# Pacing of indirect DMA issue on the GpSimd queue in the routed feed-forward kernel

A Trainium2 kernel in raw Bass, reviewed for correctness before it was run.

## The reference

~~~python
import numpy as np
import jax
import jax.numpy as jnp
def _softmax(x, axis=-1):
    return jax.nn.softmax(x, axis=axis)
def _gelu(x):
    return jax.nn.gelu(x, approximate=True)
def _silu(x):
    return jax.nn.silu(x)
def _sigmoid(x):
    return jax.nn.sigmoid(x)
def _layernorm(x, axis=-1, eps=1e-05):
    m = jnp.mean(x, axis=axis, keepdims=True)
    v = jnp.var(x, axis=axis, keepdims=True)
    return (x - m) / jnp.sqrt(v + eps)
def _scatter_add(tgt, idx, src, axis=0):
    return tgt.at[idx].add(src)
def _segment_sum(src, seg, n):
    return jax.ops.segment_sum(src, seg, n)
kernel_name = 'mk_adaln_ffn_d1_seqx_r2_b56b73'
def setup_inputs(seed: int=0):
    np.random.seed(seed)
    _w = jnp.asarray
    def _rec_inputs():
        import jax
        import jax.numpy as jnp
        _rk = jax.random.key(seed)
        x = -0.0003929 + 0.9999 * jax.random.normal(jax.random.fold_in(_rk, 1), (16, 512, 512), jnp.float32)
        _lenS = 512 - jax.random.randint(jax.random.fold_in(_rk, 7), (16,), 0, max(1, 512 // 4) + 1, jnp.int32)
        _lenS2 = 512 - jax.random.randint(jax.random.fold_in(_rk, 8), (16,), 0, max(1, 512 // 4) + 1, jnp.int32)
        fside_Bx1x1024x16_0 = 0.00222621 + 0.99962 * jax.random.normal(jax.random.fold_in(_rk, 11), (16, 1, 512, 16), jnp.float32)
        cond_1024 = -0.00745576 + 0.997402 * jax.random.normal(jax.random.fold_in(_rk, 12), (16, 512), jnp.float32)
        return (x, fside_Bx1x1024x16_0, cond_1024)
    x, fside_Bx1x1024x16_0, cond_1024 = _rec_inputs()
    def _L0_cond_setup():
        import jax, jax.numpy as jnp
        import numpy as np
        B, F_, IN, OUT, R = (32, 256, 512, 512, 16)
        key = jax.random.key(seed)
        ks = jax.random.split(key, 6)
        x = jax.random.normal(ks[0], (B, F_, IN), dtype=jnp.float32)
        u = jax.random.normal(ks[1], (B, 1, OUT, R), dtype=jnp.float32)
        v = jax.random.normal(ks[2], (B, 1, IN, R), dtype=jnp.float32)
        b = jax.random.normal(ks[3], (B, 1, OUT), dtype=jnp.float32)
        lim = 1.0 / np.sqrt(IN)
        W = jax.random.uniform(ks[4], (OUT, IN), minval=-lim, maxval=lim, dtype=jnp.float32)
        fc_bias = jax.random.uniform(ks[5], (OUT,), minval=-lim, maxval=lim, dtype=jnp.float32)
        return {'x': x, 'u': u, 'v': v, 'b': b, 'W': W, 'fc_bias': fc_bias}
    _L0_cond_all = _L0_cond_setup()
    _L0_cond_in = {k: v for k, v in _L0_cond_all.items() if k in ('W', 'fc_bias')}
    del _L0_cond_all
    def _L0_ffn_setup():
        import jax, jax.numpy as jnp
        import numpy as np
        N_BLOCKS = 16
        BLOCK = 128
        TOP_K = N_BLOCKS // 4
        key = jax.random.key(seed)
        ks = jax.random.split(key, 7)
        D, H = (512, 2048)
        s = lambda k, shape, scale: jax.random.normal(k, shape, dtype=jnp.float32) * scale
        return {'x': s(ks[0], (4, 2048, D), 1.0), 'w_router': s(ks[1], (D, N_BLOCKS), 0.03), 'b_router': s(ks[2], (N_BLOCKS,), 0.01), 'w1': s(ks[3], (H, D), 0.03), 'b1': s(ks[4], (H,), 0.01), 'w2': s(ks[5], (D, H), 0.03), 'b2': s(ks[6], (D,), 0.01)}
    _L0_ffn_all = _L0_ffn_setup()
    _L0_ffn_in = {k: v for k, v in _L0_ffn_all.items() if k in ('w_router', 'b_router', 'w1', 'b1', 'w2', 'b2')}
    del _L0_ffn_all
    return {'x': x, 'fside_Bx1x1024x16_0': fside_Bx1x1024x16_0, 'cond_1024': cond_1024, 'L0_cond_W': _L0_cond_in['W'], 'L0_cond_fc_bias': _L0_cond_in['fc_bias'], 'L0_ffn_w_router': _L0_ffn_in['w_router'], 'L0_ffn_b_router': _L0_ffn_in['b_router'], 'L0_ffn_w1': _L0_ffn_in['w1'], 'L0_ffn_b1': _L0_ffn_in['b1'], 'L0_ffn_w2': _L0_ffn_in['w2'], 'L0_ffn_b2': _L0_ffn_in['b2']}
def reference(x, fside_Bx1x1024x16_0, cond_1024, L0_cond_W, L0_cond_fc_bias, L0_ffn_w_router, L0_ffn_b_router, L0_ffn_w1, L0_ffn_b1, L0_ffn_w2, L0_ffn_b2):
    import jax
    import jax.numpy as jnp
    def _L0_cond_ref(x, u, v, b, W, fc_bias):
        import jax, jax.numpy as jnp
        import numpy as np
        B, F_, IN, OUT, R = (32, 256, 512, 512, 16)
        inch = x.shape[-1]
        r = v.shape[-1]
        z1 = jnp.einsum('bfi,bir->bfr', x, v[:, 0]) / inch
        z = jnp.einsum('bfr,bor->bfo', z1, u[:, 0]) / r
        y = jnp.einsum('bfi,oi->bfo', x, W) + fc_bias + z + b
        return jax.nn.gelu(y, approximate=False)
    def _L0_ffn_ref(x, w_router, b_router, w1, b1, w2, b2):
        import jax, jax.numpy as jnp
        import numpy as np
        N_BLOCKS = 16
        BLOCK = 128
        TOP_K = N_BLOCKS // 4
        orig_shape = x.shape
        D = orig_shape[-1]
        xf = x.reshape(-1, D)
        prob = jax.nn.softmax(xf @ w_router + b_router, axis=-1)
        _, idx = jax.lax.top_k(prob, TOP_K)
        mask = (idx[:, :, None] == jnp.arange(N_BLOCKS)[None, None, :]).any(axis=1)
        mask = mask.astype(x.dtype)
        w1b = w1.reshape(N_BLOCKS, BLOCK, D)
        b1b = b1.reshape(N_BLOCKS, BLOCK)
        w2b = jnp.transpose(w2.reshape(D, N_BLOCKS, BLOCK), (1, 2, 0))
        h = jax.nn.relu(jnp.einsum('nd,ebd->neb', xf, w1b) + b1b[None])
        y = jnp.einsum('neb,ebd,ne->nd', h, w2b, mask)
        y = y + b2[None, :]
        return y.reshape(orig_shape)
    x = x + _L0_ffn_ref(_L0_cond_ref(x, fside_Bx1x1024x16_0, fside_Bx1x1024x16_0, cond_1024[:, None, :], L0_cond_W, L0_cond_fc_bias), L0_ffn_w_router, L0_ffn_b_router, L0_ffn_w1, L0_ffn_b1, L0_ffn_w2, L0_ffn_b2)
    return x
_drawn_inputs = setup_inputs
def setup_inputs(seed=0):
    import zlib
    import numpy as np
    out = dict(_drawn_inputs(seed))
    spreads = {}
    factors = {'L0_ffn_b1': 8.0, 'L0_ffn_b2': 5.677}
    for name, (base, spread) in spreads.items():
        noise = np.random.default_rng([zlib.crc32(name.encode()), seed]).standard_normal(out[name].shape)
        drawn = base * np.exp(spread * noise) if base else spread * noise
        out[name] = jnp.asarray(drawn.astype(out[name].dtype))
    for name, factor in factors.items():
        out[name] = (out[name] * factor).astype(out[name].dtype)
    return out
~~~

## The kernel before

This version passed the check below.

Parts that the change does not touch are left out, as marked.

~~~python
from contextlib import ExitStack
import concourse.bass as bass
from concourse import mybir
P = 128
NB = 16
NTOK = 512
D = 512
NE = 16
KC = D // P
TOPK = 4
ROWS = NB * NTOK
TILE = 512
FULL = (ROWS * TOPK - NE * (TILE - 1) + TILE - 1) // TILE
HALF = TILE // 2
HALVES = (ROWS * TOPK - FULL * TILE + NE * (HALF - 1)) // HALF
NTILE = FULL + (HALVES + 1) // 2
SLOTS = 4 * NB
LAG = 28
RING = 12
LRING = RING * TILE
LREG = LRING + TILE // 2
W = D + 16
RANK = 16
SUM = 256
NSUM = ROWS // SUM
ZP = 6 * RANK
ZB = ZP + 2
WARM = 48
PRE = 46
LATE = 36
MORE = 39, 43, 55
EARLY = 12
AHEAD = EARLY + 8
ALU = mybir.AluOpType
ACT = mybir.ActivationFunctionType
AX = mybir.AxisListType
# ... lines 37 to 40 left out
LOWRANK_SCALE = 1.0 / (512 * 16)
HI, LO = 0, 1
# ... lines 43 to 65 left out
RESULT_BUFFER = result_buffers()
# ... lines 67 to 85 left out
TURN_BATCH, TURN_TILE, TAKEN = turn_counts()
# ... lines 87 to 90 left out
def adaln_ffn(nc, xT, xrow, fvT, fuT, cond, fc, wT, wrT, br, w1T, b1T, w2T, b2R, outT):
    with ExitStack() as ctx:
        def sb(name, shape, dt):
            return ctx.enter_context(nc.sbuf_tensor(name, shape, dt))
        def sem(name):
            return ctx.enter_context(nc.semaphore(name))
        xg = nc.dram_tensor("xg", (LREG * NE, W), F32, kind="Internal").ap()
        yt = nc.dram_tensor("yt", (ROWS * TOPK, D), F32, kind="Internal").ap()
        table = nc.dram_tensor("table", (P, 8), I32, kind="Internal").ap()
        gbd = nc.dram_tensor("gbd", (NB, D), F32, kind="Internal").ap()
# ... lines 101 to 156 left out
        lay = [ctx.enter_context(nc.psum_tensor(f"lay{c}", [P, 512], F32)) for c in range(2)]
        trn = [ctx.enter_context(nc.psum_tensor(f"trn{c}", [P, 512], F32)) for c in range(2)]
        hid = ctx.enter_context(nc.psum_tensor("hid", [P, 512], F32))
        rps = ctx.enter_context(nc.psum_tensor("rps", [P, 512], F32))
        yps = [ctx.enter_context(nc.psum_tensor(f"yps{c}", [P, 512], F32)) for c in range(2)]
# ... lines 162 to 194 left out
        s_yin = [sem(f"s_yin_{n}") for n in range(len(yin))]
        s_xr = [sem(f"s_xr_{n}") for n in range(len(xin))]
        s_out = [sem(f"s_out_{n}") for n in range(4)]
        s_last = [sem(f"s_last_{n}") for n in range(2)]
        s_gr = [sem(f"s_gr_{n}") for n in range(2)]
        g_z, g_id, g_up, g_tok, g_k, g_s, g_pace = (
            sem(n) for n in ("g_z", "g_id", "g_up", "g_tok", "g_k", "g_s", "g_pace"))
        p_z, p_w, p_r, p_lt, p_rk, p_cnt, p_pos, p_tn, p_f1, p_y = (
            sem(n) for n in ("p_z", "p_w", "p_r", "p_lt", "p_rk", "p_cnt", "p_pos", "p_tn", "p_f1", "p_y"))
        a_wh, a_xh, a_v, a_u, a_z, a_gel, a_exp, a_tn, a_hv, a_hh, a_w1, a_w2, a_p2, a_one, a_y = (
            sem(n) for n in ("a_wh", "a_xh", "a_v", "a_u", "a_z", "a_gel", "a_exp", "a_tn", "a_hv", "a_hh",
                             "a_w1", "a_w2", "a_p2", "a_one", "a_y"))
        v_c, v_gb, v_wl, v_xl, v_v, v_u, v_z, v_tn, v_id, v_lg, v_k, v_sub, v_keep, v_ms = (
            sem(n) for n in ("v_c", "v_gb", "v_wl", "v_xl", "v_v", "v_u", "v_z", "v_tn", "v_id", "v_lg",
                             "v_k", "v_sub", "v_keep", "v_ms"))
        v_sv, v_macc, v_ix, v_ta, v_tb, v_hl, v_w1, v_w2, v_p2, v_y, v_one, v_cnt, v_sum = (
            sem(n) for n in ("v_sv", "v_macc", "v_ix", "v_ta", "v_tb", "v_hl", "v_w1", "v_w2", "v_p2", "v_y", "v_one", "v_cnt", "v_sum"))
        block = ctx.enter_context(nc.Block())
        @block.sync
        def _(sp):
            def load_x(s):
                if s >= 4:
                    sp.wait_ge(v_xl, s - 3 if s < 6 else s - 1)
                sp.dma_start(stx[:, x_buffer(s), :], xT[s]).then_inc(s_x[x_buffer(s)], 16)
            def load_v(b):
                if b > 0:
                    sp.wait_ge(v_v, b)
                sp.dma_start(fv[:, :, :], fvT[b]).then_inc(s_fv, 16)
            def load_u(b):
                if b > 0:
                    sp.wait_ge(v_u, b)
                if b > 1:
                    sp.wait_ge(p_lt, b - 1)
                sp.dma_start(fu[0:ZP, :], fuT[b]).then_inc(s_fu, 16)
                sp.dma_start(fu[ZP:ZB, :], gbd[b:b + 1, :].broadcast_to([2, D])).then_inc(s_fu, 16)
            load_v(0)
            for s in range(4):
                load_x(s)
            for k in range(KC):
                sp.dma_start(wst[:, k, :], wT[k]).then_inc(s_w[k], 16)
            sp.dma_start(fu[0:ZP, :], fuT[0]).then_inc(s_fu, 16)
            load_v(1)
            sp.wait_ge(s_gb, 16)
            sp.dma_start(fu[ZP:ZB, :], gbd[0:1, :].broadcast_to([2, D])).then_inc(s_fu, 16)
            load_x(4)
            load_x(5)
            sp.wait_ge(v_c, 2)
            for dst, src in ((brc[0:NE, :], br), (wrz[:, :, 0:NE], wrT), (b1c[:, :], b1T)):
                sp.dma_start(dst, src).then_inc(s_br, 16)
            sp.wait_ge(g_z, 5)
            sp.dma_start(table, tzero[:, :, :].rearrange("p h f -> p (h f)")).then_inc(s_t0, 16)
            r = [sp.alloc_register(f"r_sp{n}") for n in range(4)]
            def load_tile(j):
                b = unlocked_by(j)
                if j >= FULL:
                    sp.wait_ge(s_tb, 16 * (NB + 2))
                    b = NB - 1
                else:
                    sp.wait_ge(s_tb, 16 * (b + 1))
                n, size = (experts(j), HALF) if j >= FULL else (1, TILE)
                at = []
                for h in range(n):
                    sp.reg_load(r[2 * (j % 2) + h], table[j:j + 1, 4 * h + 1:4 * h + 2])
                    at.append(sp.snap(r[2 * (j % 2) + h], min_val=0, max_val=LREG * NE - size))
                for i in range(b + 1):
                    if i + 3 > b or i == 5:
                        for q in range(4):
                            sp.wait_ge(s_sc[row_buffer(i)][q], rows_sent(i))
                if j >= FULL:
                    sp.wait_ge(s_pad, 16 * NE)
                if j < 2:
                    sp.wait_ge(v_wl, KC)
                else:
                    sp.wait_ge(p_tn, TURN_TILE[j - 2, 3] + 1)
                    sp.wait_ge(v_id, j - 1)
                    sp.wait_ge(v_w1, per_half(j - 2))
                for h in range(n):
                    sp.dma_start(gr[:, j % 2, size // P * h:size // P * (h + 1), :], xg[bass.DynSlice(at[h], size), :].rearrange(
                        "(p c) d -> p c d", p=P)).then_inc(s_gr[j % 2], 16)
                sp.dma_start(tabi[:, j % 2, :, :].rearrange("p h f -> p (h f)"),
                             table[j:j + 1, :].broadcast_to([P, 8])).then_inc(s_gr[j % 2], 16)
            def load_sum(i):
                n = len(xin)
                if i >= n:
                    sp.wait_ge(v_sum, 2 * (i - n) + 2)
                sp.dma_start(xin[i % n], xrow[i * SUM:(i + 1) * SUM, :].rearrange(
                    "(p h) d -> p h d", p=P)).then_inc(s_xr[i % n], 16)
            def load_parts(i):
                sp.dma_start(yin[i % len(yin)], yt[i * SUM * TOPK:(i + 1) * SUM * TOPK, :].rearrange(
                    "(p r) d -> p r d", p=P)).then_inc(s_yin[i % len(yin)], 16)
            for s in range(LAG + NTILE):
                b, q = divmod(s, 4)
                j = s - LAG
                if s + 6 < SLOTS:
                    load_x(s + 6)
                if q == 2 and b + 1 < NB:
                    load_u(b + 1)
                if q == 2 and b + 2 < NB:
                    load_v(b + 2)
                if 2 <= s < 2 + NE:
                    sp.dma_start(w1f[:, s - 2, :], w1T[s - 2]).then_inc(s_ws, 16)
                    sp.dma_start(w2f[:, s - 2, :], w2T[s - 2]).then_inc(s_ws, 16)
                if LAG <= s < LAG + 3 * NE and (s - LAG) % 3 == 0:
                    e = (s - LAG) // 3
                    sp.dma_start(xg[e * LREG:e * LREG + HALF, :],
                                 xrow.rearrange("r d -> (r d)")[0:HALF * W].rearrange("(r d) -> r d", d=W)
                                 ).then_inc(s_pad, 16)
                if 0 <= j + 2 < NTILE:
                    load_tile(j + 2)
                if s == SLOTS + 16:
                    sp.wait_ge(p_tn, TURN_BATCH[SLOTS - 1] + 1)
                    sp.wait_ge(v_ix, NB)
                    sp.wait_ge(v_p2, NE)
                    sp.wait_ge(v_w2, PRE)
                    sp.wait_ge(p_lt, NB)
                    sp.wait_ge(v_u, NB)
                    sp.dma_start(b2f[:, :], b2R).then_inc(s_b2, 16)
                if s == SLOTS + 16 + 8:
                    for n in (3, 4):
                        sp.wait_ge(s_y[n], results_sent(max(i for i in range(NTILE) if result_buffer(i) == n)))
                if SLOTS + 16 <= s < SLOTS + 16 + EARLY:
                    load_sum(s - SLOTS - 16)
            for n, j in enumerate((NTILE - 2, NTILE - 1)):
                sp.wait_ge(p_tn, TURN_TILE[j, chunks(j) - 1] + 1)
                sp.wait_ge(v_id, j + 1)
                for m in range(2):
                    load_sum(EARLY + 2 * n + m)
            sp.wait_ge(v_w1, per_half(NTILE - 1))
            for i in range(EARLY + 4, len(xin)):
                load_sum(i)
            sp.wait_ge(p_y, 4 * NTILE - 4 + chunks(NTILE - 1))
            for j in range(NTILE - 3, NTILE):
                sp.wait_ge(s_y[result_buffer(j)], results_sent(j))
            def load_last(h):
                sp.dma_start(yin[(NSUM - 1) % len(yin)][:, 4 * h:4 * h + 4, :],
                             yt[(NSUM - 1) * SUM * TOPK:NSUM * SUM * TOPK, :].rearrange(
                                 "(p r) d -> p r d", p=P)[:, 4 * h:4 * h + 4, :]).then_inc(s_last[h], 16)
            for i in range(len(yin)):
                load_parts(i)
            for i in range(NSUM - 1):
                sp.wait_ge(v_sum, 2 * i + 2)
                if i + len(yin) < NSUM - 1:
                    load_parts(i + len(yin))
                elif i + len(yin) == NSUM - 1:
                    for h in range(2):
                        load_last(h)
                sp.dma_start(outT[i * SUM:(i + 1) * SUM, :].rearrange("(p h) d -> p h d", p=P),
                             ys[:, i // 2 % 2, i % 2 * 2:i % 2 * 2 + 2, :]).then_inc(s_out[i % 4], 16)
                if i + len(xin) < NSUM:
                    load_sum(i + len(xin))
            i = NSUM - 1
            for h in range(2):
                sp.wait_ge(v_sum, 2 * i + 2 * h + 2)
                sp.dma_start(outT[i * SUM:(i + 1) * SUM, :].rearrange("(p h) d -> p h d", p=P)[:, h, :],
                             ys[:, i // 2 % 2, i % 2 * 2 + h, :]).then_inc(s_last[h], 16)
            for h in range(2):
                sp.wait_ge(s_last[h], 32)
            for n in range(4):
                sp.wait_ge(s_out[n], 16 * ((NSUM - 1 - n + 3) // 4))
        @block.gpsimd
        def _(pool):
            pool.memset(idf[:, :], 0.0).then_inc(g_z, 1)
            pool.memset(upper[:, :], 0.0).then_inc(g_z, 1)
            pool.memset(base[:, :], 0.0).then_inc(g_z, 1)
            pool.memset(tzero[:, :, 0:2], 0).then_inc(g_z, 1)
            pool.memset(tzero[:, :, 2:4], HALF).then_inc(g_z, 1)
            pool.wait_ge(g_z, 5)
            pool.affine_select(out=idf[:, :], in_=idf[:, :], compare_op=ALU.not_equal, fill=1.0, base=0,
                               pattern=[[-1, P]], channel_multiplier=1).then_inc(g_id, 1)
            pool.affine_select(out=upper[:, :], in_=upper[:, :], compare_op=ALU.is_ge, fill=1.0, base=0,
                               pattern=[[-1, P]], channel_multiplier=1).then_inc(g_up, 1)
            for p, each, first in ((0, LRING, 0), (32, HALF, HALF), (64, 0, 1)):
                pool.wait_ge(g_up, 1 + p // 32)
                pool.iota(base[p:p + 1, :], [[each, NE]], base=first, channel_multiplier=0,
                          allow_small_or_imprecise_dtypes=True).then_inc(g_up, 1)
            pool.wait_ge(g_up, 4)
            pool.iota(tokid[:, :], [[TOPK * P, SLOTS]], base=0, channel_multiplier=TOPK).then_inc(g_tok, 1)
            pool.iota(thr[:, :], [[TILE, NE]], base=TILE, channel_multiplier=0,
                      allow_small_or_imprecise_dtypes=True).then_inc(g_k, 1)
            pool.iota(spare[:, :], [[0, 1]], base=96, channel_multiplier=1,
                      allow_small_or_imprecise_dtypes=True).then_inc(g_k, 1)
            pool.iota(ebase[:, :], [[0, 1]], base=HALF, channel_multiplier=LREG,
                      allow_small_or_imprecise_dtypes=True).then_inc(g_k, 1)
            pool.iota(tval[:, :, 0], [[0, 2]], base=0, channel_multiplier=1).then_inc(g_k, 1)
            pool.memset(tval[:, :, 1:4], 0).then_inc(g_k, 1)
            pool.iota(twice[:, :], [[0, 1]], base=2 * 96, channel_multiplier=2,
                      allow_small_or_imprecise_dtypes=True).then_inc(g_k, 1)
            pool.iota(hoff[:, :], [[HALF, 2]], base=0, channel_multiplier=0,
                      allow_small_or_imprecise_dtypes=True).then_inc(g_k, 1)
            pool.iota(lim[:, :], [[LREG, NE]], base=LREG, channel_multiplier=0,
                      allow_small_or_imprecise_dtypes=True).then_inc(g_k, 1)
            pool.iota(order[:, :], [[1, 2]], base=0, channel_multiplier=2).then_inc(g_k, 1)
            pool.memset(sumk[:, :], 0.0).then_inc(g_s, 1)
            for k in range(KC):
                pool.wait_ge(g_s, k + 1)
                pool.affine_select(out=sumk[:, :], in_=sumk[:, :], compare_op=ALU.not_equal, fill=1.0, base=-2 * NE * k,
                                   pattern=[[-1, NE]], channel_multiplier=1).then_inc(g_s, 1)
            paced = [0]
            def rest():
                pool.memset(pace[:, :], 0.0).then_inc(g_pace, 1)
                paced[0] += 1
                pool.wait_ge(g_pace, paced[0])
            def place_rows(b, q):
                pool.wait_ge(v_ix, b + 1)
                j = 4 * (b - RING + 3) - 1
                if j >= 0:
                    pool.wait_ge(s_gr[j % 2], 32 * (j // 2 + 1))
                    pool.wait_ge(s_gr[1 - j % 2], 32 * ((j - 1) // 2 + 1))
                for k in range(TOPK):
                    pool.indirect_dma_start(
                        out=xg, out_offset=bass.IndirectOffsetOnAxis(ap=ix[:, row_buffer(b), q, k:k + 1], axis=0),
                        in_=grows[row_buffer(b)][:, q, :], in_offset=None).then_inc(s_sc[row_buffer(b)][q], 16)
                    rest()
            def place_tiles(n):
                pool.wait_ge(v_tb, n + 1)
                if n == 0:
                    pool.wait_ge(s_t0, 16)
                else:
                    pool.wait_ge(s_tb, 16 * n)
                if n < NB:
                    pool.indirect_dma_start(out=table, out_offset=bass.IndirectOffsetOnAxis(ap=tpos[:, 0:1], axis=0),
                                            in_=tval[:, :, :].rearrange("e h f -> e (h f)"),
                                            in_offset=None).then_inc(s_tb, 16)
                    return
                for h in range(2):
                    pool.indirect_dma_start(out=table.rearrange("r (h f) -> (r h) f", h=2),
                                            out_offset=bass.IndirectOffsetOnAxis(ap=thalf[:, h:h + 1], axis=0),
                                            in_=tval[:, h, :], in_offset=None).then_inc(s_tb, 16)
            def send(j, c):
                if c % 2 == 0:
                    pool.wait_ge(a_y, 2 * j + c // 2 + 1)
                else:
                    pool.wait_ge(v_y, 2 * j + c // 2 + 1)
                pool.indirect_dma_start(
                    out=yt, out_offset=bass.IndirectOffsetOnAxis(ap=ids[:, j % 8, c:c + 1], axis=0),
                    in_=yss[result_buffer(j)][:, c, :], in_offset=None, bounds_check=ROWS * TOPK - 1,
                    oob_is_err=False).then_inc(s_y[result_buffer(j)], 16)
                rest()
            for s in range(LAG + NTILE + 2):
                b, q = divmod(s, 4)
                j = s - LAG - 2
                first = s <= LAG + 2 or SLOTS + 3 <= s
                if 0 <= s - 7 < SLOTS and first:
                    place_rows((s - 7) // 4, (s - 7) % 4)
                if 0 <= j < NTILE:
                    for c in range(chunks(j)):
                        send(j, c)
                if 0 <= s - 7 < SLOTS and not first:
                    place_rows((s - 7) // 4, (s - 7) % 4)
                if q == 0 and 2 <= b <= NB:
                    place_tiles(b - 2)
                if s == 4 * (NB + 1) + 1:
                    place_tiles(NB - 1)
                if s == 4 * (NB + 1) + 4:
                    place_tiles(NB)
        @block.scalar
        def _(act):
            r = [act.alloc_register(f"r_act{n}") for n in range(6)]
            def split_w(k):
                act.wait_ge(s_w[k], 16)
                act.activation(wls[:, k, HI, :], wst[:, k, :], ACT.Copy).then_inc(a_wh, 1)
            def split_x(s):
                b, q = divmod(s, 4)
                act.wait_ge(s_x[x_buffer(s)], x_in(s))
                if b >= 2:
                    act.wait_ge(p_w, 4 * (b - 1))
                act.activation(xs[:, b % 2, :, HI, q * P:(q + 1) * P],
                               stx[:, x_buffer(s), :].rearrange("p (k t) -> p k t", k=KC), ACT.Copy).then_inc(a_xh, 1)
            def split_v(b):
                act.wait_ge(s_fv, 16 * (b + 1))
                if b > 0:
                    act.wait_ge(p_z, b)
                act.activation(vw[:, :, :, HI, :], fv[:, :, :].unsqueeze(2).broadcast_to([P, KC, 3, RANK]),
                               ACT.Copy).then_inc(a_v, 1)
            def split_u(b):
                act.wait_ge(s_fu, 32 * (b + 1))
                if b > 0:
                    act.wait_ge(p_w, 4 * b)
                act.activation(uw[:, :], fu[0:ZB, :], ACT.Copy).then_inc(a_u, 1)
            def split_z(b):
                act.wait_ge(p_z, b + 1)
                if b > 0:
                    act.wait_ge(p_w, 4 * b)
                act.activation(zs[0:ZP, :], hid[0:ZP, :], ACT.Copy, scale=LOWRANK_SCALE).then_inc(a_z, 1)
            def gelu(s):
                b, q = divmod(s, 4)
                if rows_before(b) is not None:
                    act.wait_ge(s_sc[row_buffer(b)][q], rows_sent(rows_before(b)))
                act.wait_ge(p_w, s + 1)
                act.activation(grows[row_buffer(b)][:, q, 0:D], lay[s % 2][:, :], ACT.Gelu).then_inc(a_gel, 1)
            def take_batch(s):
                n, h = TURN_BATCH[s], s % 2
                act.wait_ge(p_tn, n + 1)
                if s >= 2:
                    act.wait_ge(p_r, s // 2)
                else:
                    act.wait_ge(v_xl, 4)
                act.activation(gs[:, :, h * P:(h + 1) * P], trn[n % 2][:, :].rearrange("p (k t) -> p k t", k=KC),
                               ACT.Copy).then_inc(a_tn, 1)
            def take_tile(j, c):
                n = TURN_TILE[j, c]
                act.wait_ge(p_tn, n + 1)
                if j > 0:
                    act.wait_ge(p_f1, j)
                act.activation(gsb[:, :, HI, c * P:(c + 1) * P],
                               trn[n % 2][:, :].rearrange("p (k t) -> p k t", k=KC), ACT.Copy).then_inc(a_tn, 1)
            def split_w1(j, h):
                if j == 0:
                    act.wait_ge(s_ws, 32 * NE)
                act.wait_ge(s_gr[j % 2], rows_in(j))
                if j > 0:
                    act.wait_ge(p_f1, j)
                if h == 1:
                    act.wait_ge(p_y, 4 * PRE)
                act.reg_load(r[2 * (j % 3) + h], tabi[0:1, j % 2, h, 0:1])
                e = act.snap(r[2 * (j % 3) + h], min_val=0, max_val=NE - 1)
                act.activation(w1x[h][:, HI, :], w1f[:, bass.DynSlice(e, 1), :].rearrange("p a d -> p (a d)"),
                               ACT.Copy).then_inc(a_w1, 1)
                return e
            def presplit_w2(e):
                act.wait_ge(p_w, SLOTS)
                act.activation(w2h[:, e, :], w2f[:, e, :], ACT.Copy).then_inc(a_p2, 1)
            def hidden(j, e):
                act.wait_ge(p_f1, j + 1)
                if j > 0:
                    act.wait_ge(v_hl, j)
                n = TILE if j < FULL else HALF
                for h in range(len(e)):
                    act.activation(hv[:, h * n:(h + 1) * n], hid[:, h * n:(h + 1) * n], ACT.Relu,
                                   bias=b1c[:, bass.DynSlice(e[h], 1)]).then_inc(a_hv, 1)
            def split_hidden(j):
                act.wait_ge(a_hv, per_half(j))
                if j > 0:
                    act.wait_ge(p_y, 4 * j)
                n = chunks(j) * P
                act.activation(hh[:, 0:n], hv[:, 0:n], ACT.Copy).then_inc(a_hh, 1)
            def split_w2(j, e):
                if j > 0:
                    act.wait_ge(p_y, 4 * j)
                act.activation(w2c[:, HI, :], w2f[:, bass.DynSlice(e, 1), :].rearrange("p a d -> p (a d)"),
                               ACT.Copy).then_inc(a_w2, 1)
            def result(j, c):
                n = 2 * j + c // 2
                act.wait_ge(p_y, 4 * j + c + 1)
                if results_before(j) is not None:
                    act.wait_ge(s_y[result_buffer(j)], results_sent(results_before(j)))
                elif result_buffer(j) == 2:
                    act.wait_ge(v_xl, SLOTS)
                    act.wait_ge(p_r, SLOTS // 2)
                elif result_buffer(j) > 2:
                    b = NB - 5 + result_buffer(j)
                    for q in range(4):
                        act.wait_ge(s_sc[row_buffer(b)][q], rows_sent(b))
                if j == 1:
                    for q in range(4):
                        act.wait_ge(s_sc[2][q], rows_sent(5))
                act.activation(yss[result_buffer(j)][:, c, :], yps[c % 2][:, :], ACT.Copy).then_inc(a_y, 1)
            for dst, src in ((gb, cond), (fcr, fc)):
                act.dma_start(dst, src).then_inc(s_c, 16)
            split_v(0)
            act.wait_ge(v_one, 1)
            act.activation(zs[ZP:ZB, :], hv[ZP:ZB, :], ACT.Copy).then_inc(a_one, 1)
            act.wait_ge(v_gb, 1)
            act.dma_start(gbd, gb).then_inc(s_gb, 16)
            for s in range(4):
                split_x(s)
            for k in range(KC):
                split_w(k)
            split_z(0)
            split_u(0)
            expert = {}
            for s in range(LAG + NTILE + 1):
                b, q = divmod(s, 4)
                j = s - LAG
                if q == 0 and 1 <= b < NB:
                    split_z(b)
                if s + 4 < SLOTS:
                    split_x(s + 4)
                if q == 1 and b + 1 < NB:
                    split_v(b + 1)
                if 0 <= j - 1 < PRE:
                    split_w2(j - 1, expert[j - 1][0])
                if q == 2 and 1 <= b <= NB:
                    if b == 1:
                        act.wait_ge(v_c, 3)
                    act.activation(warm[:, :], ones[:, 0:1], ACT.Exp)
                    act.wait_ge(v_sub, b)
                    act.activation(lexp[:, :, :], lsub[:, :, :], ACT.Exp).then_inc(a_exp, 1)
                if s < SLOTS:
                    gelu(s)
                if s == 1:
                    act.wait_ge(s_br, 48)
                if 1 <= s <= SLOTS:
                    take_batch(s - 1)
                if 0 <= j < NTILE:
                    hidden(j, expert[j])
                if 0 <= j + 1 < NTILE:
                    expert[j + 1] = []
                for c in range(4):
                    if 0 <= j + 1 < NTILE and c < chunks(j + 1):
                        take_tile(j + 1, c)
                    if 0 <= j - 1 and c % 2 == 0 and c < chunks(j - 1):
# ... lines 597 to 1091 left out
def kernel(**inputs):
# ... lines 1093 to 1116 left out
    args = [nc.dram_tensor(n, v.shape, _mybir.dt.from_np(v.dtype), kind="ExternalInput").ap()
            for n, v in arrays.items()]
    args.append(nc.dram_tensor("outT", (8192, 512), _mybir.dt.float32, kind="ExternalOutput").ap())
# ... lines 1120 to 1123 left out
~~~

## The change

GpSimd issues the indirect DMAs that scatter routed rows to `xg` and expert results to `yt`. After each one, `rest()` runs a small memset on the scratch buffer `pace` to space the issues out. The change keeps the memset and its increment of `g_pace`, but no longer makes the queue wait for that memset to finish. GpSimd can then move straight to the next descriptor batch, and the scatters leave earlier.

~~~diff
--- before.py
+++ after.py
@@ -391,10 +391,8 @@
                                    pattern=[[-1, NE]], channel_multiplier=1).then_inc(g_s, 1)
             paced = [0]
             def rest():
                 pool.memset(pace[:, :], 0.0).then_inc(g_pace, 1)
-                paced[0] += 1
-                pool.wait_ge(g_pace, paced[0])
             def place_rows(b, q):
                 pool.wait_ge(v_ix, b + 1)
                 j = 4 * (b - RING + 3) - 1
                 if j >= 0:
~~~

## The check

The check is the build for the chip, then a run in the instruction-level simulator with its race detector on. The run must end, and the outputs must be finite and agree with the reference within bounds. The ways it can end:

A. it passes
B. a data race: two accesses to the same memory (SBUF, PSUM or DRAM) that nothing orders, a PSUM bank conflict among them
C. a semaphore race: a wait that different increments can meet, or an increment or clear that is not ordered with a wait and can change what the wait sees
D. deadlock or hang: instructions wait on each other for ever, whether the build finds the cycle, the simulator stops, or the run times out
E. NaN or inf turns up in an output or on the way
F. wrong values: finite, but they differ from the reference by more than the check allows
G. a read of memory that was never written or still holds another tile's data, or an access out of bounds
H. the build refuses the kernel: no space, an operand or instruction that the hardware rules do not allow, or a check of the builder such as low-precision accumulation
I. the chip stops the program with an error

## The review, before the run

**What changed.** `rest()` used to issue `pool.memset(pace[:, :], 0.0).then_inc(g_pace, 1)` and then wait for the running count. Now it only issues the memset. `paced = [0]` stays behind unused.

**Data carried by `pace`.** Every visible access is this memset, always with 0.0. No shown code reads it, so no output value can depend on it.

**Row scatters.** `place_rows` waits `v_ix` for the indices. For later batches it also waits `s_gr`, so the ring region is free.
- Source rows in `grows` are protected by `s_sc[row_buffer(b)][q]`, which `gelu` waits on before overwriting.
- The removed wait covered a memset, never a DMA. The four scatters of one slot were mutually unordered before as well.
- Safe.

**Result scatters.** `send` still waits `a_y` or `v_y` per chunk. `result` still waits `s_y[result_buffer(j)]` before reusing a result buffer. Safe.

**Table writes.** `place_tiles` is ordered by `v_tb`, `s_t0` and `s_tb`. None of these involve `g_pace`. Safe.

**Semaphore counts.**
- ROWS·TOPK is 32768, so FULL is 49, HALVES is 45 and NTILE is 72.
- `rest()` runs 256 times from `place_rows` and at most 288 times from `send`, so `g_pace` climbs to about 540, as before.
- In the shown code its only waiter was the deleted line, so no wait can be met by the wrong increment. No wait lost its producer either, so there is no hang.
- DMA semaphores are awaited at full totals, and buffer reuse is gated by those totals. Faster issue does not mix generations.

**Build and shapes.** No operand, allocation or index changed, and a memset's increment that nobody waits on, as here on `g_pace`, is legal.

**Least trusted place: successive writes of `pace`.** Take the first `place_rows(0, 0)`, at s = 7. The queue holds scatter k=0, memset of `pace`, scatter k=1, memset of `pace`, and so on up to k=3.
- No wait stands between these memsets. `pool.wait_ge(v_ix, b + 1)` comes once, before the loop.
- The indirect DMAs increment `s_sc`, which this queue does not wait on inside the loop.
- Memset k=1 therefore writes the whole range of memset k=0 with no completion edge between them. This is a write after write over identical bytes.
- `send` has the same shape, but its `a_y` or `v_y` wait comes from another engine and says nothing about the previous memset.
- The deleted `pool.wait_ge(g_pace, paced[0])` was the only completion edge.

**Does program order on one engine count?** The Trainium skill's GPSIMD Engine Reference says consecutive Pool instructions are not a barrier between the Q7 cores, and that completion gates only what waits on the semaphore. On silicon each core rewrites its own partitions in order with the same zero, so the bytes would come out right. The race detector looks for an ordering edge, not for equal values.

The rest of the kernel is written as if same-engine overlap needs a wait. `pool.wait_ge(g_z, 5)` stands before the in-place selects on `idf` and `upper`. `pool.wait_ge(g_s, k + 1)` stands before each rewrite of `sumk`. `act.wait_ge(a_hv, per_half(j))` guards ACT's own read of `hv`. Pool writes without a wait between them, such as the two `tzero` memsets and the `tval` iota and memset, touch disjoint elements.

The repeated `warm` activation is not a counterexample. A later ACT instruction increments `a_gel`, and an `act.wait_ge(p_tn, n + 1)` before the next warm activation very likely orders the two through TensorE.

The remaining doubt is whether the detector accepts write-after-write from one in-order queue. If it does, nothing else here breaks.

**Numerics.** Unchanged.

Chances: A 27%, B 66%, C 2%, D 1%, E 0.5%, F 1%, G 1%, H 1%, I 0.5%.

Forecast: B

## The result

The version failed with a data race.

~~~text
RaceCondition: Single-core race (core 0)
WRITE(pace) without proper synchronization with prior op WRITE(pace) which is Pool instruction #32, but this WRITE is only synchronized with Pool instructions through #30.
Prior Instruction I-2757 :  PL Memset out=[dt.float32@pace_set:[[16, 128], [1, 16]]] mode=Const constant=0  update:S[g_pace]++1
Current Instruction I-2761 :  PL Memset out=[dt.float32@pace_set:[[16, 128], [1, 16]]] mode=Const constant=0  update:S[g_pace]++1
~~~

## The repair

A later version passed the same check. Against the failing version:

~~~diff
--- before.py
+++ after.py
@@ -385,19 +385,22 @@
                       allow_small_or_imprecise_dtypes=True).then_inc(g_k, 1)
             pool.iota(order[:, :], [[1, 2]], base=0, channel_multiplier=2).then_inc(g_k, 1)
             pool.memset(sumk[:, :], 0.0).then_inc(g_s, 1)
             for k in range(KC):
                 pool.wait_ge(g_s, k + 1)
                 pool.affine_select(out=sumk[:, :], in_=sumk[:, :], compare_op=ALU.not_equal, fill=1.0, base=-2 * NE * k,
                                    pattern=[[-1, NE]], channel_multiplier=1).then_inc(g_s, 1)
             paced = [0]
             def rest():
+                if paced[0] > 0:
+                    pool.wait_ge(g_pace, paced[0])
                 pool.memset(pace[:, :], 0.0).then_inc(g_pace, 1)
+                paced[0] += 1
             def place_rows(b, q):
                 pool.wait_ge(v_ix, b + 1)
                 j = 4 * (b - RING + 3) - 1
                 if j >= 0:
                     pool.wait_ge(s_gr[j % 2], 32 * (j // 2 + 1))
                     pool.wait_ge(s_gr[1 - j % 2], 32 * ((j - 1) // 2 + 1))
                 for k in range(TOPK):
                     pool.indirect_dma_start(
                         out=xg, out_offset=bass.IndirectOffsetOnAxis(ap=ix[:, row_buffer(b), q, k:k + 1], axis=0),
~~~

## Why

**The fault.** In the failing version `rest()` is reduced to one statement: `pool.memset(pace[:, :], 0.0).then_inc(g_pace, 1)`. Every call writes the same whole scratch buffer, and the call no longer waits for anything. The two deleted lines, `paced[0] += 1` and `pool.wait_ge(g_pace, paced[0])`, had made GpSimd wait for each memset to complete before it went on.

**Order of events.** In `place_rows` the wait on `v_ix`, and for later batches the waits on `s_gr`, stand before the loop. Inside the loop GpSimd issues an indirect DMA, a memset of `pace`, the next indirect DMA, and the next memset of `pace`. The DMA increments `s_sc`, which this loop does not wait on. So two neighbouring memsets have no completion edge between them. They are writes to the same bytes by one engine.

The tool reports such a pair. Both instructions are Pool memsets with the same output, `pace_set:[[16, 128], [1, 16]]`, and both update `g_pace`. The earlier one is Pool instruction #32, while the later one is known to follow Pool instructions only through #30. Program order on the Pool queue did not count as ordering.

**The repair.** All three added lines act together.
- `pool.wait_ge(g_pace, paced[0])` now stands before the memset.
- `paced[0] += 1` after the memset keeps the number of memsets issued so far.
- `if paced[0] > 0:` skips the wait on the first call, where there is nothing to wait for.

The second call waits for 1, the third for 2, and so on. Only these memsets increment `g_pace` in the shown code, and each waits for all earlier ones, so the wait can be met only when the previous write is complete.

This cures the reported race, because it adds a real completion edge. It also differs from the passing original: the wait now comes after the next indirect DMA has been issued, so that DMA no longer waits for the previous memset. At most one memset is outstanding. Nothing in the repair touches the scatters, their indices or their semaphores.

**Not settled.** The message does not say which call of `rest()` it caught, nor which wait orders the later write after Pool instruction #30. It shows one race, not that no other existed; the repaired version passing speaks against another. What the pacing is for, and whether issuing scatters without it matters, is not shown.

## On a chip

Probably only the checker objects: both writes store 0.0, the shown code never reads `pace`, and the Trainium skill's GPSIMD Engine Reference says each Q7 core serves its own partitions of every instruction, so each byte is rewritten with the same value. This rests on that page and the code; no run on a chip is shown, and whether losing the pacing of the indirect DMAs would hurt there is not shown.

## The review in hindsight

The review was right, and about the right bytes. The deciding step was to ask, under "Least trusted place: successive writes of `pace`", what stood between two memsets in the loop, and to find that the DMA's `s_sc` is not waited on there. It did not stop at "no output value can depend on it", which shows that the values are harmless but not that the writes are ordered.

It then drew support from the code's own habits, while still giving a pass 27%: `pool.wait_ge(g_s, k + 1)` before each rewrite of `sumk`, and `pool.wait_ge(g_z, 5)` before the in-place selects. A kernel that waits on its own engine before such same-engine overlaps suggests that its checker demands it.

The message does not name the call, but its numbers fit the worked example, the k=0 and k=1 memsets of `place_rows(0, 0)`. The conclusion does not depend on which pair it was.

## What to carry to other kernels

When a change removes a wait, list every pair of instructions which that wait ordered, including two writes by the same engine to a scratch buffer that nobody reads. Here program order on the Pool queue did not satisfy the race detector, and equal values did not excuse the overlap. If a wait costs too much where it stands, consider moving it to just before the next conflicting access, as the repair did, instead of deleting it, and check that every other pair on the list is still ordered.
